# A change to a kernel

A Trainium2 kernel in raw Bass. Each change is traced through the code before it is run; then its result is given, and at the end why.

## The inputs

From the reference program:

~~~python
kernel_name = 'mk_prb_d1_jaxref_r4_0970cb'
_drawn_inputs = setup_inputs
def setup_inputs(seed: int=0):
    np.random.seed(seed)
    _w = jnp.asarray
    def _L0_attn_setup():
        import jax, jax.numpy as jnp
        import numpy as np
        B, L, D = (2, 512, 256)
        H, HD = (16, 64)
        LD = 64
        key = jax.random.key(seed)
        ks = jax.random.split(key, 6)
        s = lambda fan_in: 1.0 / np.sqrt(fan_in)
        x_bld = jax.random.normal(ks[0], (B, L, D), dtype=jnp.float32)
        Wq = jax.random.normal(ks[1], (D, H, HD), dtype=jnp.float32) * s(D)
        Wkv_down = jax.random.normal(ks[2], (D, LD), dtype=jnp.float32) * s(D)
        Wk_up = jax.random.normal(ks[3], (LD, H, HD), dtype=jnp.float32) * s(LD)
        Wv_up = jax.random.normal(ks[4], (LD, H, HD), dtype=jnp.float32) * s(LD)
        Wout = jax.random.normal(ks[5], (H, HD, D), dtype=jnp.float32) * s(H * HD)
        return {'x_bld': x_bld, 'Wq': Wq, 'Wkv_down': Wkv_down, 'Wk_up': Wk_up, 'Wv_up': Wv_up, 'Wout': Wout}
    _L0_attn_in = _L0_attn_setup()
    def _L0_ffn_setup():
        import jax, jax.numpy as jnp
        import numpy as np
        D_MODEL = 256
        key = jax.random.key(seed)
        k_x, k_w, k_a1, k_a2 = jax.random.split(key, 4)
        x = jax.random.normal(k_x, (4, 512, D_MODEL), dtype=jnp.float32)
        weight = jax.random.normal(k_w, (D_MODEL, D_MODEL), dtype=jnp.float32) * 0.02
        aux_weight1 = jax.random.normal(k_a1, (D_MODEL, D_MODEL), dtype=jnp.float32) * 0.02
        aux_weight2 = jax.random.normal(k_a2, (D_MODEL, D_MODEL), dtype=jnp.float32) * 0.02
        bias = jnp.zeros((D_MODEL,), dtype=jnp.float32)
        return {'x': x, 'weight': weight, 'aux_weight1': aux_weight1, 'aux_weight2': aux_weight2, 'bias': bias}
    _L0_ffn_in = _L0_ffn_setup()
    _d = {'L0_attn_x_bld': _L0_attn_in['x_bld'], 'L0_attn_Wq': _L0_attn_in['Wq'], 'L0_attn_Wkv_down': _L0_attn_in['Wkv_down'], 'L0_attn_Wk_up': _L0_attn_in['Wk_up'], 'L0_attn_Wv_up': _L0_attn_in['Wv_up'], 'L0_attn_Wout': _L0_attn_in['Wout'], 'L0_ffn_weight': _L0_ffn_in['weight'], 'L0_ffn_aux_weight1': _L0_ffn_in['aux_weight1'], 'L0_ffn_aux_weight2': _L0_ffn_in['aux_weight2'], 'L0_ffn_bias': _L0_ffn_in['bias']}
    _x0 = _d['L0_attn_x_bld']
    _d['L0_attn_x_bld'] = jax.random.normal(jax.random.fold_in(jax.random.key(seed), 1), (8, 1024, 256), dtype=_x0.dtype)
    del _x0
    return _d
def setup_inputs(seed=0):
    import zlib
    import numpy as np
    out = dict(_drawn_inputs(seed))
    spreads = {'L0_ffn_bias': (0.0, 0.1)}
    factors = {}
    for name, (base, spread) in spreads.items():
        noise = np.random.default_rng([zlib.crc32(name.encode()), seed]).standard_normal(out[name].shape)
        drawn = base * np.exp(spread * noise) if base else spread * noise
        out[name] = jnp.asarray(drawn.astype(out[name].dtype))
    for name, factor in factors.items():
        out[name] = (out[name] * factor).astype(out[name].dtype)
    return out
~~~

## The kernel

This version passes the check below. Parts that the changes do not touch are left out, as marked.

~~~python
from contextlib import ExitStack
import concourse.bass as bass
from concourse import mybir
ALU = mybir.AluOpType
ACT = mybir.ActivationFunctionType
AX = mybir.AxisListType
F32 = mybir.dt.float32
F32R = mybir.dt.float32r
P = 128
BANK = 512
LATENT = 64
HEADS, HD = 16, 64
OCTET = 8
OCTETS = HEADS // OCTET
PAIRS = OCTET // 2
LOWEST = -3.0e38
EPS = 1e-5
SEGMENT_BLOCKS = [[3, 7, 4, 0], [5, 6, 2, 1]]
PLACE = {0: 0, 3: 1, 4: 2, 7: 3, 1: 0, 2: 1, 5: 2, 6: 3}
BLOCKS = 8
SEGMENTS = 2 * OCTETS
UNITS = 4 * SEGMENTS
STEPS = OCTETS * BLOCKS * (BLOCKS + 1) // 2
SEG_STEPS = STEPS // SEGMENTS
AHEAD = 2
LAG = 2
ST_BANKS, PT_SLOTS, Y_SLOTS = 3, 4, 3
def block_of(unit):
    return SEGMENT_BLOCKS[unit // 4 % 2][unit % 4]
def segment_kind(block):
    return 0 if block in SEGMENT_BLOCKS[0] else 1
def octet_of(unit):
    return unit % UNITS // OCTET
def first_step(unit):
    n, r = divmod(unit, UNITS)
    return n * STEPS + sum(block_of(u) + 1 for u in range(r))
def key_block(unit, s):
    return block_of(unit) if s == 0 else s - 1
def max_chunks(unit):
    keys = (block_of(unit) + 1) * P
    cuts = [(0, min(keys, BANK))] + ([(BANK, keys - BANK)] if keys > BANK else [])
    return [(unit, h, k0, w) for h in range(OCTET) for k0, w in cuts]
def body_plan(batches):
    n_steps = batches * STEPS
    slots = [[] for _ in range(n_steps + 10)]
    due = [[] for _ in slots]
    for b in range(batches):
        for s in range(SEGMENTS):
            at = b * STEPS + s * SEG_STEPS
            for j in range(PAIRS):
                due[at + j].append(("Q", (b * SEGMENTS + s + 1, j)))
            if s < 2:
                for k, i in enumerate(SEGMENT_BLOCKS[s]):
                    due[at + 4 + k].append(("F", (b, i)))
                    due[at + 6 + k].append(("FA", (b, i)))
        at = b * STEPS + 2 * SEG_STEPS
        due[at + 1].append(("LN1", b + 1))
        due[at + 3].append(("LN2", b + 1))
        due[at + 5].append(("LN3", b + 1))
        for k in range(4):
            due[at + 8 + k].append(("T", (b + 1, k // 2, k % 2)))
        for k in range(2):
            due[at + 12 + k].append(("K", (b + 1, k)))
        due[at + 15].append(("KN", b + 1))
    for u in range(batches * UNITS):
        last = first_step(u) + block_of(u)
        due[last + 4].append(("R", u))
        for k in range(4):
            due[last + 5 + k].append(("RC", (u, k)))
        due[last + 9].append(("O", u))
    stream = [c for u in range(AHEAD, batches * UNITS + AHEAD) for c in max_chunks(u)]
    sent = n = 0
    step_of = [(u, s) for u in range(batches * UNITS) for s in range(block_of(u) + 1)]
    for t, slot in enumerate(slots):
        if t < n_steps:
            slot.append(("ST", (t, *step_of[t])))
        maxima, turns = [], []
        while n < len(stream) and sent < OCTET * P * (t + 1):
            maxima.append(("MAX", stream[n]))
            sent += stream[n][3]
            n += 1
            if n == len(stream) or stream[n][0] != stream[n - 1][0]:
                turns.append(("MT", stream[n - 1][0]))
        for item in turns:
            due[t + 1].insert(0, item)
        half = len(maxima) // 2
        slot += maxima[:half] + due[t] + maxima[half:]
        if LAG <= t < n_steps + LAG:
            slot.append(("PV", (t - LAG, *step_of[t - LAG])))
    return [item for slot in slots for item in slot]
def first_plan():
    plan = [("LN1", 0), ("LN2", 0), ("LN3", 0)]
    plan += [("T", (0, k // 2, k % 2)) for k in range(4)]
    plan += [("K", (0, 0)), ("K", (0, 1)), ("KN", 0)]
    plan += [("Q", (0, j)) for j in range(PAIRS)]
    for u in range(AHEAD):
        plan += [("MAX", c) for c in max_chunks(u)] + [("MT", u)]
    return plan
P0_ITEMS = ("T", "K", "KN", "Q")
P1_ITEMS = ("MT", "R", "O", "F")
class Count:
    def __init__(self, plan):
        self.at = {}
        n = {}
        for kind, key in plan:
            group = "P0" if kind in P0_ITEMS else "P1" if kind in P1_ITEMS else kind
            for name in {group, kind}:
                self.at[name, kind, key] = n.get(name, 0)
                n[name] = n.get(name, 0) + 1
    def has(self, kind, key):
        return (kind, kind, key) in self.at
    def of(self, kind, key):
        return self.at[kind, kind, key]
    def p0(self, kind, key):
        return self.at["P0", kind, key]
    def p1(self, kind, key):
        return self.at["P1", kind, key]
def build(nc, x, Wq, Wkv_down, Wk_up, Wv_up, Wout, weight, aux1, aux2, bias, out):
    B, L, D = x.shape
    C = D // P
    IN_BODY = 2
    HALF = 4 * P
    assert L == BLOCKS * P and D == 256 and B % IN_BODY == 0
    ctx = ExitStack()
    with ctx:
        def sb(name, shape, dt=F32):
            return ctx.enter_context(nc.sbuf_tensor(name, shape, dt))
        names = []
        def sem(name):
            names.append(ctx.enter_context(nc.semaphore(name)))
            return names[-1]
        q_hi = [sb(f"q_hi{i}", [P, OCTET, HALF], F32R) for i in range(2)]
        q_lo = [sb(f"q_lo{i}", [LATENT + 1, OCTET, HALF], F32R) for i in range(2)]
        k_hilo = [sb(f"k_hilo{i}", [P, L], F32R) for i in range(2)]
        k_ones = [sb(f"k_ones{i}", [LATENT + 1, L], F32R) for i in range(2)]
        latent = [sb(f"latent{i}", [P, BLOCKS, LATENT]) for i in range(2)]
        probs = sb("probs", [P, PT_SLOTS, 2 * BANK])
        p_sum = sb("p_sum", [P, 2, 2 * BANK])
        x_in = sb("x_in", [P, BLOCKS, D])
        xn = sb("xn", [P, BLOCKS, D])
        acc = sb("acc", [P, BLOCKS, D])
        xT_hi = sb("xT_hi", [P, C, L], F32R)
        xT_lo = sb("xT_lo", [P, C, L], F32R)
        y = sb("y", [P, Y_SLOTS, BANK])
        norm = sb("norm", [P, Y_SLOTS, BANK])
        wqk_hi = sb("wqk_hi", [P, C, HEADS * LATENT], F32R)
        wqk_lo = sb("wqk_lo", [P, C, HEADS * LATENT], F32R)
# ... lines 148 to 150 left out
        wkv_hi = sb("wkv_hi", [P, C, 2 * LATENT], F32R)
        wkv_lo = sb("wkv_lo", [P, C, 2 * LATENT], F32R)
# ... lines 153 to 158 left out
        maxima = sb("maxima", [P, 4, OCTET])
# ... lines 160 to 165 left out
        ps = ctx.enter_context(nc.psum_tensor("ps", [P, 8, BANK], F32))
        st_bank = [ps[:, i, :] for i in range(ST_BANKS)]
        max_bank = [ps[:, ST_BANKS + i, :] for i in range(2)]
        y_bank, p0_bank, p1_bank = ps[:, 5, :], ps[:, 6, :], ps[:, 7, :]
# ... lines 170 to 178 left out
        p0_full = sem("p0_full")
        p0_hi = sem("p0_hi")
# ... lines 181 to 187 left out
        st_full = sem("st_full")
        exp_done = sem("exp_done")
        pool_done = sem("pool_done")
        pv_done = sem("pv_done")
        y_copied = sem("y_copied")
        p1_full = sem("p1_full")
        p1_free = sem("p1_free")
        recip_done = sem("recip_done")
        y_normal = sem("y_normal")
# ... lines 197 to 213 left out
        with nc.Block() as block:
# ... lines 215 to 305 left out
            def _(dve):
# ... lines 307 to 349 left out
                for r in range(2):
                    cols = slice(r * LATENT, (r + 1) * LATENT)
                    nc.vector.tensor_copy(wkv_hi[:, :, cols], wkv_in).then_inc(dve_did, 1)
                    dve.wait_ge(dve_did, done + 3 + 2 * r)
                    nc.vector.tensor_tensor(wkv_lo[:, :, cols], wkv_in,
                                            wkv_hi[:, :, cols].bitcast(F32),
# ... lines 356 to 358 left out
                for i in range(2):
                    nc.vector.tensor_scalar(k_ones[i][LATENT:LATENT + 1, :], causal[64:65, :], 0.0,
                                            1.0, ALU.mult, ALU.add).then_inc(dve_did, 1)
        nc.all_engine_barrier(sems_to_clear=range(names[0].num, names[-1].num + 1))
        def x_blocks(xT, c, seg):
            v = xT[:, c, :].rearrange("p (a b q) -> p a b q", a=2, b=4)
            return v[:, :, 0:4:3, :] if seg % 2 == 0 else v[:, :, 1:3, :]
        def columns(unit):
            return slice(PLACE[block_of(unit)] * P, (PLACE[block_of(unit)] + 1) * P)
        def tensor_program(pe, plan):
            count = Count(plan)
            n_max = n_p0 = n_p1 = 0
            def three_passes(dst, weights, moving):
                terms = [(a, b, c) for c in range(C) for a, b in ((0, 0), (0, 1), (1, 0))]
                for n, (a, b, c) in enumerate(terms):
                    last = nc.tensor.matmul(dst, weights(a, c), moving(b, c), start=(n == 0),
                                            stop=(n == len(terms) - 1))
                return last
            def p0_ready():
                if n_p0:
                    pe.wait_ge(p0_free, n_p0)
            def p1_ready():
                if n_p1:
                    pe.wait_ge(p1_free, n_p1)
            for kind, key in plan:
                if kind == "ST":
                    t, unit, s = key
                    kb = key_block(unit, s)
                    seg, par = unit // 4 % 2, unit // UNITS % 2
                    blk = slice(kb * P, (kb + 1) * P)
                    if s == 0 and count.has("MT", unit):
                        n = count.of("MT", unit)
                        pe.wait_ge(row_placed[n % 4], 16 * (n // 4 + 1))
                    for g in range(2):
                        n = 2 * t + g
                        if n >= ST_BANKS:
                            pe.wait_ge(exp_done, n - ST_BANKS + 1)
                        bank = st_bank[n % ST_BANKS]
                        nc.tensor.matmul(bank, k_hilo[par][:, blk],
                                         q_hi[seg][:, g:OCTET:2, columns(unit)],
                                         start=True, stop=False)
                        nc.tensor.matmul(bank, k_ones[par][:, blk],
                                         q_lo[seg][:, g:OCTET:2, columns(unit)],
                                         start=False, stop=True).then_inc(st_full, 1)
                elif kind == "PV":
                    t, unit, s = key
                    par = unit // UNITS % 2
                    for g in range(2):
                        if s == 0:
                            pe.wait_ge(pool_done, 2 * t + g + 1)
                            if unit > 0:
                                pe.wait_ge(y_copied, unit)
                        else:
                            pe.wait_ge(exp_done, 2 * t + g + 1)
                        last = nc.tensor.matmul(y_bank[g * LATENT:(g + 1) * LATENT, :],
                                                latent[par][:, key_block(unit, s), :],
                                                probs[:, t % PT_SLOTS, g * BANK:(g + 1) * BANK],
                                                start=(s == 0), stop=(s == block_of(unit)))
                    last.then_inc(pv_done, 1)
                elif kind == "MAX":
                    unit, h, k0, w = key
                    seg, par = unit // 4, unit // UNITS % 2
                    if n_max >= 2:
                        pe.wait_ge(max_free, n_max - 1)
                    if count.has("Q", (seg, h // 2)):
                        n = count.of("Q", (seg, h // 2))
                        pe.wait_ge(q_twice[h // 2], 32 * (n // PAIRS + 1))
                    nc.tensor.matmul(max_bank[n_max % 2][:, 0:w], q_hi[seg % 2][:, h, columns(unit)],
                                     k_hilo[par][:, k0:k0 + w], start=True,
                                     stop=True).then_inc(max_full, 1)
                    n_max += 1
                elif kind == "MT":
                    p1_ready()
                    if block_of(key) < 4:
                        pe.wait_ge(max_free, n_max_of[key])
                    else:
                        pe.wait_ge(max_joined, count_joined(plan, key))
                    nc.tensor.transpose(p1_bank[0:OCTET, 0:P], maxima[:, key % 4, :],
                                        ident[:, :]).then_inc(p1_full, 1)
                    n_p1 += 1
                elif kind == "R":
                    p1_ready()
                    last_step = first_step(key) + block_of(key)
                    pe.wait_ge(pool_done, 2 * last_step + 2)
                    for g in range(2):
                        part = slice(g * BANK, (g + 1) * BANK)
                        src = (probs[:, last_step % PT_SLOTS, part] if block_of(key) == 0
                               else p_sum[:, key % 2, part])
                        last = nc.tensor.matmul(p1_bank[g * LATENT:(g + 1) * LATENT, :], ones[:, :],
                                                src, start=True, stop=True)
                    last.then_inc(p1_full, 1)
                    n_p1 += 1
                elif kind == "O":
                    p1_ready()
                    pe.wait_ge(y_normal, key + 1)
                    for j in range(PAIRS):
                        last = nc.tensor.matmul(p1_bank[:, 0:D], norm[:, key % Y_SLOTS, j * P:(j + 1) * P],
                                                wvo[:, octet_of(key) * PAIRS + j, :],
                                                start=(j == 0), stop=(j == PAIRS - 1))
                    last.then_inc(p1_full, 1)
                    n_p1 += 1
                elif kind == "F":
                    p1_ready()
                    tok = slice(key[1] * P, (key[1] + 1) * P)
                    three_passes(p1_bank[:, 0:D], lambda a, c: (xT_hi, xT_lo)[a][:, c, tok],
                                 lambda b, c: (wff_hi, wff_lo)[b][:, c, :]).then_inc(p1_full, 1)
                    n_p1 += 1
                elif kind == "T":
                    p0_ready()
                    b, c, half = key
                    pe.wait_ge(xn_ready, count.of("LN3", b) + 1)
                    for k in range(4):
                        last = nc.tensor.transpose(p0_bank[:, k * P:(k + 1) * P],
                                                   xn[:, 4 * half + k, c * P:(c + 1) * P],
                                                   ident[:, :])
                    last.then_inc(p0_full, 1)
                    n_p0 += 1
                elif kind == "K":
                    p0_ready()
                    tok = slice(key[1] * HALF, (key[1] + 1) * HALF)
                    three_passes(p0_bank, lambda a, c: (wkv_hi, wkv_lo)[a][:, c, :],
                                 lambda b, c: (xT_hi, xT_lo)[b][:, c, tok]).then_inc(p0_full, 1)
                    n_p0 += 1
                elif kind == "KN":
                    p0_ready()
                    for kb in range(BLOCKS):
                        last = nc.tensor.matmul(p0_bank[:, kb * LATENT:(kb + 1) * LATENT],
                                                k_hilo[key % 2][:, kb * P:(kb + 1) * P],
                                                ident2[:, :], start=True, stop=True)
                    last.then_inc(p0_full, 1)
                    n_p0 += 1
                elif kind == "Q":
                    p0_ready()
                    seg, j = key
                    at = (seg % SEGMENTS // 2 * PAIRS + j) * P
                    three_passes(p0_bank, lambda a, c: (wqk_hi, wqk_lo)[a][:, c, at:at + P],
                                 lambda b, c: x_blocks((xT_hi, xT_lo)[b], c, seg)
                                 ).then_inc(p0_full, 1)
                    n_p0 += 1
                if kind == "MAX":
                    n_max_of[key[0]] = n_max
        n_max_of = {}
        def count_joined(plan, unit):
            units = [key for kind, key in plan if kind == "MT" and block_of(key) >= 4]
            return units.index(unit) + 1
        def scalar_program(act, plan):
            count = Count(plan)
            n_p0 = 0
            def segment_left(seg):
                if seg >= 2:
                    act.wait_ge(st_full, 2 * (seg - 1) * SEG_STEPS)
            for kind, key in plan:
                if kind == "ST":
                    t, unit, s = key
                    old = t - PT_SLOTS
                    for g in range(2):
                        act.wait_ge(st_full, 2 * t + g + 1)
                        if g == 0 and old >= 0:
                            act.wait_ge(pv_done, old + 1)
                            old_unit = max(u for u in range(unit + 1) if first_step(u) <= old)
                            diagonal = first_step(old_unit) == old
                            if diagonal and block_of(old_unit) == 0:
                                act.wait_ge(p1_full, count.p1("R", old_unit) + 1)
                            elif diagonal:
                                act.wait_ge(pool_done, 2 * old + 4)
                            else:
                                act.wait_ge(pool_done, 2 * old + 2)
                        nc.scalar.activation(probs[:, t % PT_SLOTS, g * BANK:(g + 1) * BANK],
                                             st_bank[(2 * t + g) % ST_BANKS],
                                             ACT.Exp).then_inc(exp_done, 1)
                elif kind == "PV" and key[2] == block_of(key[1]):
                    t, unit, s = key
                    act.wait_ge(pv_done, t + 1)
                    if unit >= Y_SLOTS:
                        act.wait_ge(y_normal, unit - Y_SLOTS + 1)
                    nc.scalar.activation(y[:, unit % Y_SLOTS, :], y_bank, ACT.Copy).then_inc(y_copied, 1)
                elif kind == "MT":
                    act.wait_ge(p1_full, count.p1(kind, key) + 1)
                    n = count.of(kind, key)
                    if n >= 4:
                        act.wait_ge(row_placed[n % 4], 16 * (n // 4))
                    nc.scalar.activation(neg_rows[:, n % 4, :], p1_bank[0:OCTET, 0:P], ACT.Copy,
                                         scale=-1.0).then_inc(p1_free, 1)
                elif kind == "R":
                    act.wait_ge(p1_full, count.p1(kind, key) + 1)
                    if key >= Y_SLOTS:
                        act.wait_ge(p1_full, count.p1("O", key - Y_SLOTS) + 1)
                    nc.scalar.activation(norm[:, key % Y_SLOTS, :], p1_bank,
                                         ACT.Copy).then_inc(p1_free, 1)
                elif kind == "FA":
                    n = count.of("F", key)
                    act.wait_ge(p1_free, count.p1("F", key) + 1)
                    nc.scalar.activation(ff[:, 2 + n % 2, :], ff[:, n % 2, :],
                                         ACT.Tanh).then_inc(tanh_done, 1)
                elif kind == "LN2":
                    act.wait_ge(var_ready, count.of("LN1", key) + 1)
                    nc.scalar.activation(ln[:, 1, :], ln[:, 0, :], ACT.Sqrt).then_inc(sqrt_done, 1)
                elif kind in P0_ITEMS:
                    act.wait_ge(p0_full, count.p0(kind, key) + 1)
                    if kind == "T":
                        b, c, half = key
                        nc.scalar.activation(xT_hi[:, c, half * HALF:(half + 1) * HALF], p0_bank,
                                             ACT.Copy).then_inc(p0_hi, 2)
                    elif kind == "K":
                        par, tok = key[0] % 2, slice(key[1] * HALF, (key[1] + 1) * HALF)
                        nc.scalar.activation(k_hilo[par][:, tok], p0_bank,
                                             ACT.Copy).then_inc(p0_hi, 1)
                        nc.scalar.activation(k_ones[par][0:LATENT, tok], p0_bank[0:LATENT, :],
                                             ACT.Copy).then_inc(p0_hi, 1)
                    elif kind == "KN":
                        nc.scalar.activation(
# ... lines 570 to 579 left out
        def vector_program(dve, plan):
            count = Count(plan)
            n_max = n_chain = 0
            def chained(ins):
                nonlocal n_chain
                n_chain += 1
                ins.then_inc(ln_chain, 1)
                dve.wait_ge(ln_chain, n_chain)
            for kind, key in plan:
# ... lines 589 to 645 left out
                elif kind == "LN1":
# ... lines 647 to 654 left out
                    nc.vector.tensor_scalar(ln[:, 0, :], mean_var[:, :, 1], EPS, None,
                                            ALU.add).then_inc(var_ready, 1)
                elif kind == "LN3":
                    dve.wait_ge(sqrt_done, count.of("LN2", key) + 1)
                    chained(nc.vector.reciprocal(ln[:, 2, :], ln[:, 1, :]))
                    chained(nc.vector.tensor_tensor(ln[:, 3, :], ln[:, 2, :], ln[:, 2, :],
# ... lines 661 to 667 left out
                    for i in range(BLOCKS):
                        last = nc.vector.tensor_scalar(xn[:, i, :], x_in[:, i, :],
                                                       mean_var[:, i, 0:1], ln[:, 1, i:i + 1],
                                                       ALU.subtract, ALU.mult)
                    last.then_inc(xn_ready, 1)
                elif kind in P0_ITEMS:
                    n = count.p0(kind, key)
                    dve.wait_ge(p0_hi, 2 * n + 2)
                    if kind == "T":
                        b, c, half = key
                        tok = slice(half * HALF, (half + 1) * HALF)
                        nc.vector.tensor_tensor(xT_lo[:, c, tok], p0_bank,
                                                xT_hi[:, c, tok].bitcast(F32),
                                                ALU.subtract).then_inc(p0_free, 1)
                    elif kind == "K":
                        par, tok = key[0] % 2, slice(key[1] * HALF, (key[1] + 1) * HALF)
                        nc.vector.tensor_tensor(k_hilo[par][LATENT:P, tok], p0_bank[LATENT:P, :],
                                                k_hilo[par][LATENT:P, tok].bitcast(F32),
                                                ALU.subtract).then_inc(p0_free, 1)
                    elif kind == "KN":
                        dve.sem_inc(p0_free, 1)
                    elif kind == "Q":
                        seg, j = key
                        for g in range(2):
                            rows = slice(g * LATENT, (g + 1) * LATENT)
                            last = nc.vector.tensor_tensor(
                                q_lo[seg % 2][0:LATENT, 2 * j + g, :], p0_bank[rows, :],
                                q_hi[seg % 2][rows, 2 * j + g, :].bitcast(F32), ALU.subtract)
                        last.then_inc(p0_free, 1)
        def gpsimd_program(pool, plan):
            count = Count(plan)
            for kind, key in plan:
                if kind != "ST":
                    continue
                t, unit, s = key
                slot = t % PT_SLOTS
                for g in range(2):
                    part = slice(g * BANK, (g + 1) * BANK)
                    pool.wait_ge(exp_done, 2 * t + g + 1)
                    if s == 0:
                        v = probs[:, slot, part].rearrange("p (h q) -> p h q", q=P)
                        nc.gpsimd.affine_select(
                            out=v, in_=v, pattern=[[0, 4], [1, P]], compare_op=ALU.is_ge, fill=0.0,
                            base=0, channel_multiplier=-1).then_inc(pool_done, 1)
                        continue
                    if s == 1:
                        if unit >= 2:
                            pool.wait_ge(p1_full, count.p1("R", unit - 2) + 1)
                        other = probs[:, (t - 1) % PT_SLOTS, part]
                    else:
                        other = p_sum[:, unit % 2, part]
                    pool.wait_ge(pool_done, 2 * t + g - 1)
                    nc.gpsimd.tensor_tensor(p_sum[:, unit % 2, part], other, probs[:, slot, part],
                                            ALU.add).then_inc(pool_done, 1)
        x_by_turn = x.rearrange("(t n) l d -> t n l d", n=IN_BODY)
        out_by_turn = out.rearrange("(t n) l d -> t n l d", n=IN_BODY)
        def sync_program(sp, plan, turn):
            count = Count(plan)
            for kind, key in plan:
                if kind == "Q":
                    seg, j = key
                    sp.wait_ge(p0_hi, 2 * count.p0(kind, key) + 2)
                    top, low = slice(0, LATENT), slice(LATENT, P)
                    buf = q_hi[seg % 2]
                    sp.dma_start(buf[low, 2 * j, :].bitcast(F32),
                                 buf[top, 2 * j, :].bitcast(F32)).then_inc(q_twice[j], 16)
                    sp.dma_start(buf[top, 2 * j + 1, :].bitcast(F32),
                                 buf[low, 2 * j + 1, :].bitcast(F32)).then_inc(q_twice[j], 16)
                elif kind == "MT":
                    n = count.of(kind, key)
                    sp.wait_ge(p1_free, count.p1(kind, key) + 1)
                    row = q_lo[key // 4 % 2][LATENT:LATENT + 1, :, columns(key)]
                    sp.dma_start(row.bitcast(F32),
                                 neg_rows[:, n % 4, :].bitcast(F32)).then_inc(row_placed[n % 4], 16)
                elif kind == "O" and octet_of(key) == 1:
                    i = block_of(key)
                    sp.wait_ge(p1_free, count.p1(kind, key) + 1)
                    sp.dma_start(out_by_turn[turn, key // UNITS, i * P:(i + 1) * P, :],
                                 acc[:, i, :]).then_inc(stored[segment_kind(i)], 16)
                elif kind == "LN1" and key > 0:
                    sp.wait_ge(ff_added, BLOCKS * key)
                    at = (turn + key // IN_BODY) % (B // IN_BODY) if key >= IN_BODY else turn
                    nxt = x_by_turn[at, key % IN_BODY]
                    sp.dma_start(x_in[:, :, :], nxt.rearrange("(i p) d -> p i d", p=P)
                                 ).then_inc(x_loaded, 16)
            for j in range(PAIRS):
                sp.wait_ge(q_twice[j], 32 * sum(k == "Q" and key[1] == j for k, key in plan))
            turned = sum(k == "MT" for k, _ in plan)
            for i in range(min(4, turned)):
                sp.wait_ge(row_placed[i], 16 * ((turned - i + 3) // 4))
            outputs = sum(k == "O" and octet_of(u) == 1 for k, u in plan)
            if outputs:
                for s in range(2):
                    sp.wait_ge(stored[s], 16 * outputs // 2)
# ... lines 762 to 764 left out
                def _(pe):
                    tensor_program(pe, plan)
                @block.scalar
                def _(act):
                    scalar_program(act, plan)
                @block.vector
                def _(dve):
                    vector_program(dve, plan)
                @block.gpsimd
                def _(pool):
                    gpsimd_program(pool, plan)
                @block.sync
                def _(sp):
                    sync_program(sp, plan, turn)
            nc.all_engine_barrier(sems_to_clear=range(names[0].num, names[-1].num + 1))
        run(first_plan(), 0)
        plan = body_plan(IN_BODY)
        with nc.Fori(0, B // IN_BODY) as turn:
            run(plan, turn)
_INS = ["L0_attn_x_bld", "L0_attn_Wq", "L0_attn_Wkv_down", "L0_attn_Wk_up", "L0_attn_Wv_up",
        "L0_attn_Wout", "L0_ffn_weight", "L0_ffn_aux_weight1", "L0_ffn_aux_weight2", "L0_ffn_bias"]
def kernel(**inputs):
# ... lines 787 to 791 left out
    for name in _INS:
        a = np.ascontiguousarray(inputs[name])
        arrays[f"in_{name}"] = a
        args.append(nc.dram_tensor(f"in_{name}", a.shape, F32, kind="ExternalInput").ap())
    shape = arrays["in_L0_attn_x_bld"].shape
    args.append(nc.dram_tensor("out_x", shape, F32, kind="ExternalOutput").ap())
# ... lines 798 to 801 left out
~~~

## The check

Each version is built for the chip and then run in the instruction-level simulator with its race detector on. The run must end, and the outputs must be finite and agree with the reference within bounds. A version can fail by a data race, a semaphore race, a deadlock, NaN or inf, wrong values, a read of memory that it has not written, or a refusal by the build. The simulator fills memory that was never written with NaN and refuses most reads of bytes that still belong to an earlier tile.

## Change 1, to the kernel above

~~~diff
--- before.py
+++ after.py
@@ -24,7 +24,7 @@
 SEG_STEPS = STEPS // SEGMENTS
 AHEAD = 2
 LAG = 2
-ST_BANKS, PT_SLOTS, Y_SLOTS = 3, 4, 3
+ST_BANKS, PT_SLOTS, Y_SLOTS, SUM_SLOTS = 3, 4, 3, 3
 def block_of(unit):
     return SEGMENT_BLOCKS[unit // 4 % 2][unit % 4]
 def segment_kind(block):
@@ -40,59 +40,77 @@
     keys = (block_of(unit) + 1) * P
     cuts = [(0, min(keys, BANK))] + ([(BANK, keys - BANK)] if keys > BANK else [])
     return [(unit, h, k0, w) for h in range(OCTET) for k0, w in cuts]
+OFF_PE = ("QL", "TL", "KL", "FT", "FA", "RC", "LN1", "LN2", "LN3")
+def two_parts(kind, key):
+    return [(kind + "0", key), (kind, key)]
 def body_plan(batches):
     n_steps = batches * STEPS
-    slots = [[] for _ in range(n_steps + 10)]
+    slots = [[] for _ in range(n_steps + 12)]
     due = [[] for _ in slots]
     for b in range(batches):
         for s in range(SEGMENTS):
             at = b * STEPS + s * SEG_STEPS
             for j in range(PAIRS):
-                due[at + j].append(("Q", (b * SEGMENTS + s + 1, j)))
+                due[at + 2 * j] += two_parts("Q", (b * SEGMENTS + s + 1, j))
+                due[at + 2 * j + 1].append(("QL", (b * SEGMENTS + s + 1, j)))
             if s < 2:
                 for k, i in enumerate(SEGMENT_BLOCKS[s]):
-                    due[at + 4 + k].append(("F", (b, i)))
-                    due[at + 6 + k].append(("FA", (b, i)))
+                    due[at + 2 * k + 1].append(("F", (b, i)))
+                    due[at + 2 * k + 2].append(("FT", (b, i)))
+                    due[at + 2 * k + 3].append(("FA", (b, i)))
         at = b * STEPS + 2 * SEG_STEPS
         due[at + 1].append(("LN1", b + 1))
         due[at + 3].append(("LN2", b + 1))
         due[at + 5].append(("LN3", b + 1))
         for k in range(4):
             due[at + 8 + k].append(("T", (b + 1, k // 2, k % 2)))
+            due[at + 9 + k].append(("TL", (b + 1, k // 2, k % 2)))
         for k in range(2):
-            due[at + 12 + k].append(("K", (b + 1, k)))
-        due[at + 15].append(("KN", b + 1))
+            due[at + 13 + k] += two_parts("K", (b + 1, k))
+            due[at + 14 + k].append(("KL", (b + 1, k)))
+        due[at + 16].append(("KN", b + 1))
     for u in range(batches * UNITS):
         last = first_step(u) + block_of(u)
-        due[last + 4].append(("R", u))
+        due[last + (4 if block_of(u) == 0 else 5)].append(("R", u))
         for k in range(4):
-            due[last + 5 + k].append(("RC", (u, k)))
-        due[last + 9].append(("O", u))
+            due[last + 6 + k].append(("RC", (u, k)))
+        due[last + 11] += two_parts("O", u)
     stream = [c for u in range(AHEAD, batches * UNITS + AHEAD) for c in max_chunks(u)]
     sent = n = 0
     step_of = [(u, s) for u in range(batches * UNITS) for s in range(block_of(u) + 1)]
     for t, slot in enumerate(slots):
-        if t < n_steps:
-            slot.append(("ST", (t, *step_of[t])))
-        maxima, turns = [], []
+        chunks, turns = [], []
         while n < len(stream) and sent < OCTET * P * (t + 1):
-            maxima.append(("MAX", stream[n]))
+            chunks.append(("MAX", stream[n]))
             sent += stream[n][3]
             n += 1
             if n == len(stream) or stream[n][0] != stream[n - 1][0]:
                 turns.append(("MT", stream[n - 1][0]))
         for item in turns:
-            due[t + 1].insert(0, item)
-        half = len(maxima) // 2
-        slot += maxima[:half] + due[t] + maxima[half:]
+            due[t + 2].insert(0, item)
+        work = [("ST", (t, *step_of[t], g)) for g in range(2)] if t < n_steps else []
+        work += due[t]
         if LAG <= t < n_steps + LAG:
-            slot.append(("PV", (t - LAG, *step_of[t - LAG])))
+            work.append(("PV", (t - LAG, *step_of[t - LAG])))
+        n_chunks = len(chunks)
+        on_pe = [k for k, item in enumerate(work) if item[0] not in OFF_PE]
+        for k, item in enumerate(work):
+            slot.append(item)
+            if k in on_pe:
+                done = on_pe.index(k) + 1
+                while len(chunks) > (len(on_pe) - done) * n_chunks / len(on_pe):
+                    slot.append(chunks.pop(0))
+        slot += chunks
     return [item for slot in slots for item in slot]
 def first_plan():
     plan = [("LN1", 0), ("LN2", 0), ("LN3", 0)]
-    plan += [("T", (0, k // 2, k % 2)) for k in range(4)]
-    plan += [("K", (0, 0)), ("K", (0, 1)), ("KN", 0)]
-    plan += [("Q", (0, j)) for j in range(PAIRS)]
+    for k in range(4):
+        plan += [("T", (0, k // 2, k % 2)), ("TL", (0, k // 2, k % 2))]
+    for k in range(2):
+        plan += two_parts("K", (0, k)) + [("KL", (0, k))]
+    plan.append(("KN", 0))
+    for j in range(PAIRS):
+        plan += two_parts("Q", (0, j)) + [("QL", (0, j))]
     for u in range(AHEAD):
         plan += [("MAX", c) for c in max_chunks(u)] + [("MT", u)]
     return plan
@@ -135,7 +153,7 @@
         k_ones = [sb(f"k_ones{i}", [LATENT + 1, L], F32R) for i in range(2)]
         latent = [sb(f"latent{i}", [P, BLOCKS, LATENT]) for i in range(2)]
         probs = sb("probs", [P, PT_SLOTS, 2 * BANK])
-        p_sum = sb("p_sum", [P, 2, 2 * BANK])
+        p_sum = sb("p_sum", [P, SUM_SLOTS, 2 * BANK])
         x_in = sb("x_in", [P, BLOCKS, D])
         xn = sb("xn", [P, BLOCKS, D])
         acc = sb("acc", [P, BLOCKS, D])
@@ -368,11 +386,12 @@
         def tensor_program(pe, plan):
             count = Count(plan)
             n_max = n_p0 = n_p1 = 0
-            def three_passes(dst, weights, moving):
-                terms = [(a, b, c) for c in range(C) for a, b in ((0, 0), (0, 1), (1, 0))]
-                for n, (a, b, c) in enumerate(terms):
-                    last = nc.tensor.matmul(dst, weights(a, c), moving(b, c), start=(n == 0),
-                                            stop=(n == len(terms) - 1))
+            def three_passes(dst, weights, moving, chunks=range(C)):
+                for c in chunks:
+                    for n, (a, b) in enumerate(((0, 0), (0, 1), (1, 0))):
+                        last = nc.tensor.matmul(dst, weights(a, c), moving(b, c),
+                                                start=(c == 0 and n == 0),
+                                                stop=(c == C - 1 and n == 2))
                 return last
             def p0_ready():
                 if n_p0:
@@ -382,24 +401,23 @@
                     pe.wait_ge(p1_free, n_p1)
             for kind, key in plan:
                 if kind == "ST":
-                    t, unit, s = key
+                    t, unit, s, g = key
                     kb = key_block(unit, s)
                     seg, par = unit // 4 % 2, unit // UNITS % 2
                     blk = slice(kb * P, (kb + 1) * P)
-                    if s == 0 and count.has("MT", unit):
+                    if g == 0 and s == 0 and count.has("MT", unit):
                         n = count.of("MT", unit)
                         pe.wait_ge(row_placed[n % 4], 16 * (n // 4 + 1))
-                    for g in range(2):
-                        n = 2 * t + g
-                        if n >= ST_BANKS:
-                            pe.wait_ge(exp_done, n - ST_BANKS + 1)
-                        bank = st_bank[n % ST_BANKS]
-                        nc.tensor.matmul(bank, k_hilo[par][:, blk],
-                                         q_hi[seg][:, g:OCTET:2, columns(unit)],
-                                         start=True, stop=False)
-                        nc.tensor.matmul(bank, k_ones[par][:, blk],
-                                         q_lo[seg][:, g:OCTET:2, columns(unit)],
-                                         start=False, stop=True).then_inc(st_full, 1)
+                    n = 2 * t + g
+                    if n >= ST_BANKS:
+                        pe.wait_ge(exp_done, n - ST_BANKS + 1)
+                    bank = st_bank[n % ST_BANKS]
+                    nc.tensor.matmul(bank, k_hilo[par][:, blk],
+                                     q_hi[seg][:, g:OCTET:2, columns(unit)],
+                                     start=True, stop=False)
+                    nc.tensor.matmul(bank, k_ones[par][:, blk],
+                                     q_lo[seg][:, g:OCTET:2, columns(unit)],
+                                     start=False, stop=True).then_inc(st_full, 1)
                 elif kind == "PV":
                     t, unit, s = key
                     par = unit // UNITS % 2
@@ -443,20 +461,22 @@
                     for g in range(2):
                         part = slice(g * BANK, (g + 1) * BANK)
                         src = (probs[:, last_step % PT_SLOTS, part] if block_of(key) == 0
-                               else p_sum[:, key % 2, part])
+                               else p_sum[:, key % SUM_SLOTS, part])
                         last = nc.tensor.matmul(p1_bank[g * LATENT:(g + 1) * LATENT, :], ones[:, :],
                                                 src, start=True, stop=True)
                     last.then_inc(p1_full, 1)
                     n_p1 += 1
-                elif kind == "O":
-                    p1_ready()
-                    pe.wait_ge(y_normal, key + 1)
-                    for j in range(PAIRS):
+                elif kind in ("O0", "O"):
+                    if kind == "O0":
+                        p1_ready()
+                        pe.wait_ge(y_normal, key + 1)
+                    for j in (0, 1) if kind == "O0" else (2, 3):
                         last = nc.tensor.matmul(p1_bank[:, 0:D], norm[:, key % Y_SLOTS, j * P:(j + 1) * P],
                                                 wvo[:, octet_of(key) * PAIRS + j, :],
                                                 start=(j == 0), stop=(j == PAIRS - 1))
-                    last.then_inc(p1_full, 1)
-                    n_p1 += 1
+                    if kind == "O":
+                        last.then_inc(p1_full, 1)
+                        n_p1 += 1
                 elif kind == "F":
                     p1_ready()
                     tok = slice(key[1] * P, (key[1] + 1) * P)
@@ -473,12 +493,16 @@
                                                    ident[:, :])
                     last.then_inc(p0_full, 1)
                     n_p0 += 1
-                elif kind == "K":
-                    p0_ready()
+                elif kind in ("K0", "K"):
+                    if kind == "K0":
+                        p0_ready()
                     tok = slice(key[1] * HALF, (key[1] + 1) * HALF)
-                    three_passes(p0_bank, lambda a, c: (wkv_hi, wkv_lo)[a][:, c, :],
-                                 lambda b, c: (xT_hi, xT_lo)[b][:, c, tok]).then_inc(p0_full, 1)
-                    n_p0 += 1
+                    last = three_passes(p0_bank, lambda a, c: (wkv_hi, wkv_lo)[a][:, c, :],
+                                        lambda b, c: (xT_hi, xT_lo)[b][:, c, tok],
+                                        chunks=[0 if kind == "K0" else 1])
+                    if kind == "K":
+                        last.then_inc(p0_full, 1)
+                        n_p0 += 1
                 elif kind == "KN":
                     p0_ready()
                     for kb in range(BLOCKS):
@@ -487,14 +511,17 @@
                                                 ident2[:, :], start=True, stop=True)
                     last.then_inc(p0_full, 1)
                     n_p0 += 1
-                elif kind == "Q":
-                    p0_ready()
+                elif kind in ("Q0", "Q"):
+                    if kind == "Q0":
+                        p0_ready()
                     seg, j = key
                     at = (seg % SEGMENTS // 2 * PAIRS + j) * P
-                    three_passes(p0_bank, lambda a, c: (wqk_hi, wqk_lo)[a][:, c, at:at + P],
-                                 lambda b, c: x_blocks((xT_hi, xT_lo)[b], c, seg)
-                                 ).then_inc(p0_full, 1)
-                    n_p0 += 1
+                    last = three_passes(p0_bank, lambda a, c: (wqk_hi, wqk_lo)[a][:, c, at:at + P],
+                                        lambda b, c: x_blocks((xT_hi, xT_lo)[b], c, seg),
+                                        chunks=[0 if kind == "Q0" else 1])
+                    if kind == "Q":
+                        last.then_inc(p0_full, 1)
+                        n_p0 += 1
                 if kind == "MAX":
                     n_max_of[key[0]] = n_max
         n_max_of = {}
@@ -509,23 +536,22 @@
                     act.wait_ge(st_full, 2 * (seg - 1) * SEG_STEPS)
             for kind, key in plan:
                 if kind == "ST":
-                    t, unit, s = key
+                    t, unit, s, g = key
                     old = t - PT_SLOTS
-                    for g in range(2):
-                        act.wait_ge(st_full, 2 * t + g + 1)
-                        if g == 0 and old >= 0:
-                            act.wait_ge(pv_done, old + 1)
-                            old_unit = max(u for u in range(unit + 1) if first_step(u) <= old)
-                            diagonal = first_step(old_unit) == old
-                            if diagonal and block_of(old_unit) == 0:
-                                act.wait_ge(p1_full, count.p1("R", old_unit) + 1)
-                            elif diagonal:
-                                act.wait_ge(pool_done, 2 * old + 4)
-                            else:
-                                act.wait_ge(pool_done, 2 * old + 2)
-                        nc.scalar.activation(probs[:, t % PT_SLOTS, g * BANK:(g + 1) * BANK],
-                                             st_bank[(2 * t + g) % ST_BANKS],
-                                             ACT.Exp).then_inc(exp_done, 1)
+                    act.wait_ge(st_full, 2 * t + g + 1)
+                    if g == 0 and old >= 0:
+                        act.wait_ge(pv_done, old + 1)
+                        old_unit = max(u for u in range(unit + 1) if first_step(u) <= old)
+                        diagonal = first_step(old_unit) == old
+                        if diagonal and block_of(old_unit) == 0:
+                            act.wait_ge(p1_full, count.p1("R", old_unit) + 1)
+                        elif diagonal:
+                            act.wait_ge(pool_done, 2 * old + 4)
+                        else:
+                            act.wait_ge(pool_done, 2 * old + 2)
+                    nc.scalar.activation(probs[:, t % PT_SLOTS, g * BANK:(g + 1) * BANK],
+                                         st_bank[(2 * t + g) % ST_BANKS],
+                                         ACT.Exp).then_inc(exp_done, 1)
                 elif kind == "PV" and key[2] == block_of(key[1]):
                     t, unit, s = key
                     act.wait_ge(pv_done, t + 1)
@@ -545,7 +571,7 @@
                         act.wait_ge(p1_full, count.p1("O", key - Y_SLOTS) + 1)
                     nc.scalar.activation(norm[:, key % Y_SLOTS, :], p1_bank,
                                          ACT.Copy).then_inc(p1_free, 1)
-                elif kind == "FA":
+                elif kind == "FT":
                     n = count.of("F", key)
                     act.wait_ge(p1_free, count.p1("F", key) + 1)
                     nc.scalar.activation(ff[:, 2 + n % 2, :], ff[:, n % 2, :],
@@ -670,23 +696,22 @@
                                                        mean_var[:, i, 0:1], ln[:, 1, i:i + 1],
                                                        ALU.subtract, ALU.mult)
                     last.then_inc(xn_ready, 1)
-                elif kind in P0_ITEMS:
-                    n = count.p0(kind, key)
-                    dve.wait_ge(p0_hi, 2 * n + 2)
-                    if kind == "T":
+                elif kind in ("TL", "KL", "KN", "QL"):
+                    dve.wait_ge(p0_hi, 2 * count.p0(kind if kind == "KN" else kind[0], key) + 2)
+                    if kind == "TL":
                         b, c, half = key
                         tok = slice(half * HALF, (half + 1) * HALF)
                         nc.vector.tensor_tensor(xT_lo[:, c, tok], p0_bank,
                                                 xT_hi[:, c, tok].bitcast(F32),
                                                 ALU.subtract).then_inc(p0_free, 1)
-                    elif kind == "K":
+                    elif kind == "KL":
                         par, tok = key[0] % 2, slice(key[1] * HALF, (key[1] + 1) * HALF)
                         nc.vector.tensor_tensor(k_hilo[par][LATENT:P, tok], p0_bank[LATENT:P, :],
                                                 k_hilo[par][LATENT:P, tok].bitcast(F32),
                                                 ALU.subtract).then_inc(p0_free, 1)
                     elif kind == "KN":
                         dve.sem_inc(p0_free, 1)
-                    elif kind == "Q":
+                    elif kind == "QL":
                         seg, j = key
                         for g in range(2):
                             rows = slice(g * LATENT, (g + 1) * LATENT)
@@ -699,26 +724,26 @@
             for kind, key in plan:
                 if kind != "ST":
                     continue
-                t, unit, s = key
+                t, unit, s, g = key
                 slot = t % PT_SLOTS
-                for g in range(2):
-                    part = slice(g * BANK, (g + 1) * BANK)
-                    pool.wait_ge(exp_done, 2 * t + g + 1)
-                    if s == 0:
-                        v = probs[:, slot, part].rearrange("p (h q) -> p h q", q=P)
-                        nc.gpsimd.affine_select(
-                            out=v, in_=v, pattern=[[0, 4], [1, P]], compare_op=ALU.is_ge, fill=0.0,
-                            base=0, channel_multiplier=-1).then_inc(pool_done, 1)
-                        continue
-                    if s == 1:
-                        if unit >= 2:
-                            pool.wait_ge(p1_full, count.p1("R", unit - 2) + 1)
-                        other = probs[:, (t - 1) % PT_SLOTS, part]
-                    else:
-                        other = p_sum[:, unit % 2, part]
-                    pool.wait_ge(pool_done, 2 * t + g - 1)
-                    nc.gpsimd.tensor_tensor(p_sum[:, unit % 2, part], other, probs[:, slot, part],
-                                            ALU.add).then_inc(pool_done, 1)
+                part = slice(g * BANK, (g + 1) * BANK)
+                pool.wait_ge(exp_done, 2 * t + g + 1)
+                if s == 0:
+                    v = probs[:, slot, part].rearrange("p (h q) -> p h q", q=P)
+                    nc.gpsimd.affine_select(
+                        out=v, in_=v, pattern=[[0, 4], [1, P]], compare_op=ALU.is_ge, fill=0.0,
+                        base=0, channel_multiplier=-1).then_inc(pool_done, 1)
+                    continue
+                sums = p_sum[:, unit % SUM_SLOTS, part]
+                if s == 1:
+                    if g == 0 and unit >= SUM_SLOTS:
+                        pool.wait_ge(p1_full, count.p1("R", unit - SUM_SLOTS) + 1)
+                    other = probs[:, (t - 1) % PT_SLOTS, part]
+                else:
+                    other = sums
+                pool.wait_ge(pool_done, 2 * t + g - 1)
+                nc.gpsimd.tensor_tensor(sums, other, probs[:, slot, part],
+                                        ALU.add).then_inc(pool_done, 1)
         x_by_turn = x.rearrange("(t n) l d -> t n l d", n=IN_BODY)
         out_by_turn = out.rearrange("(t n) l d -> t n l d", n=IN_BODY)
         def sync_program(sp, plan, turn):
~~~

### Trace

**1. The hunks in order.**
- `SUM_SLOTS` = 3 is new.
- `OFF_PE` and `two_parts` are new. In `body_plan`, Q goes to offsets 0, 2, 4, 6 with QL one later. F/FT/FA go to 2k+1, 2k+2, 2k+3. TL and KL are split off, K moves to 13 and 14, KN to 16.
- R moves to `last + (4 if block_of(u) == 0 else 5)`, RC to last+6..9, O0 and O to last+11. MT moves to `due[t + 2]`.
- ST carries g, and MAX chunks are spread between the PE items.
- `first_plan` gets the same splits.
- `p_sum` grows to 3 slots, 4 KiB more per partition.
- `three_passes` takes `chunks`. O, K and Q each become two PE items on p1_bank or p0_bank.
- The ACT ST branch loses its g loop, and Tanh moves to FT.
- DVE takes the low parts under TL, KL and QL.
- The Pool R wait becomes `unit - SUM_SLOTS`, for g == 0 only.

**2. `three_passes` and the halves.** K0 runs c=0 with start at n=0. K runs c=1 with stop at n=2. Only the first matmul of the six has start=True. Between the halves only MAX chunks can be inserted, since `due[...] += two_parts(...)` keeps the pair adjacent, and MAX writes banks 3 and 4. The zero region belongs to one bank, so the accumulation in bank 6 is untouched. O0 takes j=0,1 and O takes j=2,3, start at 0 and stop at 3, in bank 7. Both groups are whole.

**3. P0 counting.** `Count` puts T, K, KN and Q in P0. K0, Q0 and the low items stay outside. `count.p0(kind[0], key)` maps "QL" to "Q", "TL" to "T" and "KL" to "K". ACT still handles Q once, after p0_full. PE starts the next item after p0_free ≥ n_p0, and QL increments that. The low item precedes the next P0 item: in slot at+9 the list is TL(0), T(1), because k=0 appends first. In slot at+14 it is KL(0), K0(1), K(1). DVE waits only on p0_hi, so nothing circles here.

**4. Does MAX outrun Q?** The stream in segment 0 holds units 2 and 3 first, (5+1)·1024 elements, slots 0 to 5. Unit 4 starts in slot 6 and needs Q j=0 from slot 0. Heads 6 and 7 come about four slots later, while Q j=3 is in slot 6. In segment 1, units 6 and 7 take 5 slots, so unit 8 has heads 6,7 in offset 8, again after Q at 6. The order holds.

**5. p_sum slots.** Unit 3 has block 0 and writes no p_sum. Unit 4 at s=1 waits for R(1), the last reader of slot 1. The g=1 half follows on the same queue after the g=0 wait was met, and R(1) covers both halves in its single increment. `R` reads `key % SUM_SLOTS`, the same index. This place holds.

**6. norm and y with three slots.** ACT R(key) waits for O(key-3). Unit sizes run 4, 8, 5, 1, 6, 7, 3, 2. The smallest sum of three neighbours is 3+2+4 = 9, so R(key) lies at 9+5 = 14 after last(key-3), against O at 11. The y copy lies at 9+2 = 11 against the final RC at 9. Neither order inverts.

**7. ACT ST against R: trips by hand.** The probs slot of step old = t-4 is reused by
`act.wait_ge(p1_full, count.p1("R", old_unit) + 1)` when that step is a diagonal of block 0. First steps are: unit 0 at 0, unit 1 at 4, unit 2 at 12, unit 3 at 17, unit 4 at 18. Unit 3 has block 0, so its only step is 17. At t = 21 (unit 4, s=3), g = 0, old is 17, old_unit is 3, and diagonal is true. ACT therefore stands before Exp(21,0) until R(3) completes on PE.

**8. Can PE reach R(3) without ACT?** R(3) is due at 17+4 = 21. Slot 21 on PE begins with ST(21,0) and ST(21,1). ST(21,1) is n = 43, which waits exp_done ≥ 41. That is Exp n = 40, step 20 g=0, before the blocked instruction. ST(21,0) needs 40. Both pass.

The next question is what stands between them and R(3) in P1 order. R(2) has block 4 and last = 16, so the new formula gives 16+5 = 21, the same slot. The unit loop appends u=2 before u=3, so the list has R(2) and then R(3). Before the change R(2) was at 20, one slot ahead of the blocking ST.

R(3) on PE begins with `p1_ready()`, which is `pe.wait_ge(p1_free, n_p1)`, with n_p1 already counting R(2). The increment for R(2) comes only from ACT:
`nc.scalar.activation(norm[:, key % Y_SLOTS, :], p1_bank, ACT.Copy).then_inc(p1_free, 1)`.
In ACT's plan order, that item is behind ST(21,0) and ST(21,1), since `work` begins with the ST items and `due[t]` follows. ACT's sequencer is in order, so the copy cannot be reached.

**9. Closing the cycle.** ACT at Exp(21,0) waits for p1_full from R(3). PE at R(3) waits for p1_free from the copy of R(2). That copy is queued on ACT behind Exp(21,0). No other printed line supplies the missing count: p1_free receives one per P1 item, and p1_full cannot pass R(2)'s value without R(3). MT or F items around the slot cannot help: those ahead of R(2) in P1 order are already counted, and later ones stand behind R(3) on PE. The MAX redistribution only moves chunks between these items. The cycle needs no particular timing.

**10. Remaining places.** FT(n) waits p1_free for F(n), at slot 2k+2 after F at 2k+1. FA(0) is in slot 3 and FA(1) in slot 5 before F(2), so ff[0] is read by Tanh before reuse, provided DVE's FA waits tanh_done; that line is in the left-out part of `vector_program`. T starts at offset 8 of segment 2, after the last Q at 6 that reads the old xT. For batch ends, O of unit 15 falls at offset 10 of the next batch. It touches acc block 1, whose FA comes only in segment 1. No earlier stop shows in the printed lines.

**11. Weighing.** The only finding is the ACT–PE cycle in slot 21 of the first loop body. It is certain on every schedule and comes before any output is stored. The left-out DVE lines cannot break it, since both waits and the missing increment are printed. The forecast is a hang there.

Verdict before the run: it deadlocks (chance of passing: 3 in 100).

### Result

The version deadlocked.

~~~text
DeadlockException: Deadlock detected!
simulate(): machine quiescent with 8 timeline(s) still parked — deadlock:
  Core 0: ACT waits for PE, PE waits for ACT.
  The program has branches, so an instruction said to be still to come may never run.
  Core 0: ACT is stuck at I-4305 (Activation, kernel.py:552): p1_full (Sem129) is 14 and must be >= 15. PE I-662 (Matmult, kernel.py:392) adds 1 on each pass of its loop, and PE is stuck in that loop at I-1127; 111 more instructions would add to it.
  Core 0: PE is stuck at I-1127 (EventSemaphore, just before kernel.py:465): p1_free (Sem130) is 13 and must be >= 14. ACT I-4183 (Activation, kernel.py:566) adds 1 on each pass of its loop, and ACT is stuck in that loop at I-4305; 111 more instructions would add to it.
  Core 0: SP is stuck at I-7785 (DMACopy, kernel.py:757): p0_hi (Sem110) is 12 and must be >= 14. ACT I-4138 (Activation, kernel.py:603) adds 1 on each pass of its loop, and ACT is stuck in that loop at I-4305; 81 more instructions would add to it.
  Core 0: DVE is stuck at I-5660 (EventSemaphore, just before kernel.py:622): max_full (Sem116) is 64 and must be >= 65. PE I-634 (Matmult, kernel.py:444) adds 1 on each pass of its loop, and PE is stuck in that loop at I-1127; 383 more instructions would add to it.
  Core 0: PL is stuck at I-7049 (EventSemaphore, just before kernel.py:745): exp_done (Sem125) is 42 and must be >= 43. ACT I-4134 (Activation, kernel.py:552) adds 1 on each pass of its loop, and ACT is stuck in that loop at 
~~~

## Trying a fix

Steps 8 and 9 found this. R(2) is the fourteenth P1 item and R(3) the fifteenth, hence p1_full 14 of 15 at ACT and p1_free 13 of 14 at PE. R of the block-4 unit has to return to slot 20.

~~~diff
--- before.py
+++ after.py
@@ -72,5 +72,5 @@
     for u in range(batches * UNITS):
         last = first_step(u) + block_of(u)
-        due[last + (4 if block_of(u) == 0 else 5)].append(("R", u))
+        due[last + (4 if block_of(u) in (0, 4) else 5)].append(("R", u))
         for k in range(4):
             due[last + 6 + k].append(("RC", (u, k)))
~~~

R(2) falls in slot 20, so its ACT copy precedes Exp(21,0). The only P1 item left before R(3) in slot 21 is F, likely freed by DVE; no MT or O falls there. Units 10, 18 and 26 gain the same order. The norm, y and p_sum distances still hold. The remaining risk is an ordering or race in left-out DVE lines that the early stop hid. Chance of passing: 86 in 100.

The patched version passed the check.

The pass confirms that R(2) one slot earlier breaks the wait between ACT and PE; the patched version was not run on a chip. The patch cures the fault. It gives up the fifth slot before R for block-4 units alone. Putting the R items ahead of a slot's ST items looks like another place to mend, untried. That DVE frees F is a guess at left-out lines.

## Why change 1 failed

Each engine meets its items in plan order, so two waits that each need the other engine's later item never end. This comes from the code and the message. In the passing kernel every R was at `last + 4`, so R(2)'s copy came ahead of Exp(21,0). A chip would hang too (not run), since the Trainium skill's PSUM page calls ScalarE's queue strict FIFO and the missing counts do not depend on timing.

The trace in hindsight. The forecast before the first run was right, and step 8 decided it; steps 7 and 9 name the two waits that the message prints.

Step 4 is false in "unit 8 has heads 6,7 in offset 8". Units 2 to 7 send 24 × 1024 elements, so unit 8 starts in slot 24. At two heads a slot, heads 6 and 7 fall in slot 27, offset 9. The conclusion stands, as Q j=3 is at offset 6.

Step 10 leaned on the left-out DVE lines for `tanh_done`. The failing run stopped before it could settle the later ordering; the patched version's pass raises no objection to it in the simulator.

To carry over. When a change shifts the plan slots of items that share one bank through full and free semaphores, list the items of each slot. Check that the copy which frees the bank precedes, on its own engine, any instruction that waits for the next item in that bank.
